# A change to a kernel

A Trainium2 kernel in raw Bass. Each change is traced through the code before it is run; then its result is given, and at the end why.

## The inputs

From the reference program:

~~~python
kernel_name = 'mk_audio_tower_d1_tok_audfeat1024_r4_acee5c'
~~~

The reference program's inputs, by name, type and shape:

~~~text
x: float32 [128, 125, 256]
L0_tok_Wv: float32 [256, 256]
L0_tok_bv: float32 [256]
L0_tok_Wo: float32 [256, 256]
L0_tok_bo: float32 [256]
L0_tok_decay_w: float32 [32]
L0_attn_log_dt: float32 [256]
L0_attn_log_A_real: float32 [256, 32]
L0_attn_A_imag: float32 [256, 32]
L0_attn_C: float32 [256, 32, 2]
L0_attn_D: float32 [256]
L0_ffn_rW1: float32 [256, 1024]
L0_ffn_rb1: float32 [1024]
L0_ffn_rW2: float32 [1024, 1024]
L0_ffn_rb2: float32 [1024]
L0_ffn_rW3: float32 [1024, 8]
L0_ffn_rb3: float32 [8]
L0_ffn_eW1: float32 [8, 256, 1024]
L0_ffn_eb1: float32 [8, 1024]
L0_ffn_eW2: float32 [8, 1024, 256]
L0_ffn_eb2: float32 [8, 256]
~~~

## The kernel

This version passes the check below. Parts that the changes do not touch are left out, as marked.

~~~python
from contextlib import ExitStack
import concourse.bass as bass
from concourse import mybir
F32 = mybir.dt.float32
F32R = mybir.dt.float32r
BF16 = mybir.dt.bfloat16
I32 = mybir.dt.int32
ALU = mybir.AluOpType
ACT = mybir.ActivationFunctionType
AX = mybir.AxisListType.X
P = 128
B, TIN, C = 128, 125, 256
T = TIN + 1
TAPS = 32
NM = 32
CC = C // P
HID = 1024
HC = HID // P
E = 8
CAP = int(T / E * 1.25)
SL = E * CAP
HSL = SL // 2
EPS = 1e-5
GB = 4
NG = B // GB
GT = GB * T
PAIRS = B // 2
STEP = 4
TURNS = PAIRS // STEP
LPAD = 256
HANKEL = 64
# ... lines 32 to 41 left out
def wait(eng, sem, value):
    if isinstance(value, int) and value <= 0:
        return
    eng.wait_ge(sem, value)
# ... lines 46 to 50 left out
    def __init__(self, eng, sem, base=0):
        self.eng, self.sem, self.base, self.n = eng, sem, base, 0
# ... lines 53 to 56 left out
def split(chain, eng, hi, lo, src):
    chain.step(eng.tensor_copy(hi, src))
    chain.step(eng.tensor_tensor(lo, src, hi.bitcast(F32), ALU.subtract))
def matmul3(pe, out, w_hi, w_lo, x_hi, x_lo, start, stop):
    pe.matmul(out, w_hi, x_hi, start=start, stop=False)
    pe.matmul(out, w_hi, x_lo, start=False, stop=False)
    return pe.matmul(out, w_lo, x_hi, start=False, stop=stop)
# ... lines 64 to 82 left out
def load_hankel(eng, scratch, hankel, i, s):
    n = HANKEL // HANKEL_SLOTS
    rows = bass.AP(scratch["kern"].tensor, (i * HANKEL + s * n) * LPAD, [[1, T], [LPAD, n], [1, P]])
    eng.dma_start(hankel["rows"][:, s * n:(s + 1) * n, :], rows).then_inc(hankel["loaded"][s], 16)
def phase_tokens(nc, A, scratch, xn, hankel):
    h1_dram, kern_dram, taps_dram = scratch["h1"], scratch["kern"], scratch["taps"]
    with ExitStack() as ctx:
        def sb(name, shape, dt=F32):
            return ctx.enter_context(nc.sbuf_tensor(name, shape, dt))
        def sem(name):
            return ctx.enter_context(nc.semaphore(name))
# ... lines 94 to 116 left out
        h1 = xn
# ... lines 118 to 123 left out
        far_space = ExitStack()
        def far(name, shape, dt=F32):
            return far_space.enter_context(nc.sbuf_tensor(name, shape, dt, side="right"))
# ... lines 127 to 150 left out
        hankel["rows"] = hankel["space"].enter_context(nc.sbuf_tensor("rows_in", [T, HANKEL, P], F32, side="right"))
        ps_s = [ctx.enter_context(nc.psum_tensor(f"ps_s{n}", [P, 512], F32)) for n in range(STEP)]
        ps_h = [ctx.enter_context(nc.psum_tensor(f"ps_h{n}", [P, 512], F32)) for n in range(STEP)]
# ... lines 154 to 186 left out
        def load_x(sp, u, k):
            for t in (slice(0, 112), slice(112, TIN)):
                sp.dma_start(x_in[t, k], A["x"][bass.ds(2 * u, 2), t].rearrange("b t c -> t b c"))\
                  .then_inc(x_loaded[k], 16)
        block = ctx.enter_context(nc.Block())
        @block.sync
        def _(sp):
            sp.dma_start(wo[:], A["L0_tok_Wo"].rearrange("(k p) n -> p k n", p=P)).then_inc(weights_in, 16)
            sp.dma_start(wv[:], A["L0_tok_Wv"].rearrange("(k p) n -> p k n", p=P)).then_inc(weights_in, 16)
            sp.dma_start(bo_row[:], A["L0_tok_bo"].rearrange("(a n) -> a n", a=1)).then_inc(weights_in, 16)
            sp.dma_start(tap_all[:], bass.AP(A["L0_tok_decay_w"].tensor, 0, [[0, P], [1, TAPS]]))\
# ... lines 198 to 216 left out
            for s in range(2):
                load_hankel(sp, scratch, hankel, 0, s)
            turn(TURNS, load=False)
            for s in range(2, HANKEL_SLOTS):
                load_hankel(sp, scratch, hankel, 0, s)
# ... lines 222 to 224 left out
        def _(pool):
# ... lines 226 to 254 left out
            m, at = 1, 0
            while m < NB:
# ... lines 257 to 263 left out
                cmul(pr[at][:], pi[at][:], zr[:], zi[:], zr[:], zi[:], q0[:, :, 0, :])
                zr, zi, at, m = pr[at], pi[at], 1 - at, 2 * m
# ... lines 266 to 268 left out
            while m < NA:
# ... lines 270 to 272 left out
                if 2 * m < NA:
                    cmul(pr[at][:], pi[at][:], zr[:], zi[:], zr[:], zi[:], q0[:, :, 0, :])
                    zr, zi, at = pr[at], pi[at], 1 - at
# ... lines 276 to 300 left out
        def _(act):
            act.dma_start(bv[:], A["L0_tok_bv"].rearrange("(c p) -> p c", p=P),
                          allow_slow_non_contiguous=True).then_inc(weights_in, 16)
            act.wait_ge(consts_made, 1)
            act.dma_start(tap_row[0:1, TIN - TAPS:TIN], A["L0_tok_decay_w"].rearrange("(a n) -> a n", a=1))\
# ... lines 306 to 310 left out
            act.dma_start(logs[:, 0:2], A["L0_attn_log_dt"].rearrange("(c p) -> p c", p=P),
                          allow_slow_non_contiguous=True).then_inc(modes_in, 16)
            act.dma_start(logs[:, 2:2 + CC * NM].rearrange("p (c n) -> p c n", c=CC),
                          A["L0_attn_log_A_real"].rearrange("(c p) n -> p c n", p=P)).then_inc(modes_in, 16)
            act.dma_start(a_im[:], A["L0_attn_A_imag"].rearrange("(c p) n -> p c n", p=P)).then_inc(modes_in, 16)
            act.dma_start(c_in[:], A["L0_attn_C"].rearrange("(c p) n r -> p c n r", p=P)).then_inc(modes_in, 16)
            act.dma_start(d_skip[:], A["L0_attn_D"].rearrange("(c p) -> p c", p=P),
                          allow_slow_non_contiguous=True).then_inc(modes_in, 16)
            def normalise(i, k):
                if k == 0:
                    wait_apart(act, norm_ready, i + 1, passed_act)
                for j in range(2):
                    n = 2 * k + j
                    b = xn[:, bass.ds(2 * (i * STEP + k) + j, 1), :].rearrange("p o c -> p (o c)")
                    act.activation(b, b, ACT.Identity, bias=shift[:, n:n + 1], scale=rstd[:, n:n + 1])\
                       .then_inc(norm_done, 1)
            def turn(i, conv=True, proj=True, norm=True):
# ... lines 328 to 333 left out
                for k in range(STEP + 1):
                    if norm and k < STEP:
                        wait_apart(act, h1_stored[k], 16 * (i - 1), passed_act)
                    if proj and k < STEP:
                        v = (i - 1) * STEP + k
                        wait_apart(act, proj_done, v + 1, passed_act)
                        act.copy(h1[:, bass.ds(2 * v, 2), :], ps_h[k][0:T, :].rearrange("p (b c) -> p b c", b=2))\
# ... lines 341 to 353 left out
        def _(dve):
# ... lines 355 to 373 left out
            for j in range(2):
                low = slice(PART, 2 * PART)
# ... lines 376 to 505 left out
def phase_states(nc, A, scratch, xn, hankel, raw1):
# ... lines 507 to 513 left out
    y_dram, rows_in, toep_loaded = scratch["y"], hankel["rows"], hankel["loaded"]
    with ExitStack() as ctx:
        toep = ctx.enter_context(nc.sbuf_tensor("toep", [T, UNITS * CH, T], F32))
        ps = [ctx.enter_context(nc.psum_tensor(f"ps_y{n}", [P, CH, P], F32)) for n in range(BANKS)]
        toep_ready = ctx.enter_context(nc.semaphore("toep_ready"))
        y_done = ctx.enter_context(nc.semaphore("y_done"))
        y_ready = ctx.enter_context(nc.semaphore("y_ready"))
        y_stored = ctx.enter_context(nc.semaphore("y_stored"))
        raw_in = ctx.enter_context(nc.semaphore("raw_in"))
        passed_dve = ctx.enter_context(nc.semaphore("b_passed_dve"))
        block = ctx.enter_context(nc.Block())
        @block.sync
        def _(sp):
            def turn(i):
                for s in range(SLOTS):
                    wait(sp, toep_ready, (i - 1) * SLOTS + s + 1)
                    load_hankel(sp, scratch, hankel, i, s)
            with sp.Fori(1, TURNS_B) as i:
                turn(i)
            sp.dma_start(raw1[:], A["L0_ffn_rW1"].rearrange("(k p) n -> p k n", p=P)).then_inc(raw_in, 16)
# ... lines 534 to 536 left out
        def _(dve):
            def turn(i):
                for s in range(SLOTS):
                    dve.wait_ge(toep_loaded[s], 16 * (i + 1))
                    wait_apart(dve, y_done, (i - 1) * UNITS + (s + 1) * LD, passed_dve)
                    h = slice(s * LD * CH, (s + 1) * LD * CH)
                    dve.tensor_copy(toep[:, h, :], rows_in[:, h, T - 1::-1]).then_inc(toep_ready, 1)
# ... lines 544 to 547 left out
        def _(pe):
            def turn(i):
                for n in range(UNITS):
                    if n % LD == 0:
                        pe.wait_ge(toep_ready, i * SLOTS + n // LD + 1)
                    wait(pe, y_ready, i * UNITS + n - BANKS + 1)
                    for c in range(CH):
                        h = (i * UNITS + n) * CH + c
                        last = pe.matmul(ps[n % BANKS][0:T, c, :], toep[:, n * CH + c, :], xn[:, :, bass.ds(h, 1)].rearrange("p b o -> p (b o)"),
                                         start=True, stop=True)
                    last.then_inc(y_done, 1)
            turn(0)
            with pe.Fori(1, TURNS_B) as i:
                turn(i)
        @block.scalar
        def _(act):
            def turn(i):
                for n in range(UNITS):
                    h = (i * UNITS + n) * CH
                    act.wait_ge(y_done, i * UNITS + n + 1)
                    act.copy(xn[:, :, bass.ds(h, CH)], ps[n % BANKS][0:T].rearrange("p h b -> p b h")).then_inc(y_ready, 1)
            turn(0)
            with act.Fori(1, TURNS_B // 2) as i:
                turn(i)
            act.wait_ge(y_ready, C // CH // 2)
            for n in range(4):
                b = slice(n * B // 4, (n + 1) * B // 4)
# ... lines 575 to 581 stand in the diff
    MM = 4
    with ExitStack() as ctx:
        def sb(name, shape, dt=F32, side="left"):
            return ctx.enter_context(nc.sbuf_tensor(name, shape, dt, side=side))
        def sem(name):
            return ctx.enter_context(nc.semaphore(name))
        a1_hi = sb("a1_hi", [P, HC, GT], F32R)
        a1_lo = sb("a1_lo", [P, HC, GT], F32R)
        w["w2_hi"] = sb("w2_hi", [P, HC, HID], F32R)
        w["w2_lo"] = sb("w2_lo", [P, HC, HID], F32R)
        x2_part = [sb(f"x2_part{n}", [T, GB, C], BF16) for n in range(3)]
        x2_rest = sb("x2_rest", [T, GB, C])
        rows = sb("rows", [P, CC, E, GB, CAP])
        onehot = sb("onehot", [T, GB * E, CAP], BF16)
        logT = sb("logT", [2 * E, GT])
        logit = sb("logit", [T, GB, E])
        ex = sb("ex", [T, GB, E])
        prob = sb("prob", [T, GB, E])
        key = sb("key", [T, GB, E])
        first = sb("first", [T, GB, E])
        rest = sb("rest", [T, GB, E])
        chosen = sb("chosen", [T, GB, E])
        chosen_bf = sb("chosen_bf", [T, GB * E], BF16)
        m1 = sb("m1", [T, GB])
        m2 = sb("m2", [T, GB])
        w["w1_hi"] = sb("w1_hi", [P, CC, HID], F32R)
        w["w1_lo"] = sb("w1_lo", [P, CC, HID], F32R)
        w["rb1"], w["rb2"], w["rb3"] = sb("rb1", [P, HC]), sb("rb2", [P, HC]), sb("rb3", [P, E])
        raw3 = sb("raw3", [P, HC, E])
        h1 = sb("c_h1", [T, GB, C])
        y = sb("c_y", [T, GB, C])
        h2 = sb("c_h2", [T, GB, C])
        x2 = sb("c_x2", [T, GB, C])
        stats = sb("c_stats", [T, GB, 6])
        mv = sb("c_mv", [T, GB, 2])
        var = sb("c_var", [T, GB])
        rstd = sb("c_rstd", [T, GB])
        newton = sb("c_newton", [T, GB])
        shift = sb("c_shift", [T, GB])
        xT_hi = sb("xT_hi", [P, CC, GT], F32R)
        xT_lo = sb("xT_lo", [P, CC, GT], F32R)
        a2_hi = sb("a2_hi", [P, HC, GT], F32R, side="right")
        a2_lo = sb("a2_lo", [P, HC, GT], F32R, side="right")
        w["w3"] = sb("w3", [P, HC, 2 * E], F32R, side="right")
        relu = sb("relu", [P, RELU, GT], side="right")
        ps_m = [ctx.enter_context(nc.psum_tensor(f"ps_m{n}", [P, 512], F32)) for n in range(MM)]
        ps_x = [ctx.enter_context(nc.psum_tensor(f"ps_x{n}", [P, 512], F32)) for n in range(3)]
        ps_l = ps_x[2]
        ps_r = ctx.enter_context(nc.psum_tensor("ps_r", [P, 512], F32))
        logit_ps = ps_r[0:T, 0:GB * 2 * E].rearrange("p (b e) -> p b e", b=GB)
        pos_ps = ps_r[0:T, GB * 2 * E:GB * 3 * E]
        h1_in = sem("c_h1_in")
        y_in = sem("c_y_in")
        h2_ready = sem("c_h2_ready")
        h2_stored = sem("c_h2_stored")
        stats_done = sem("c_stats_done")
        aggr_done = sem("c_aggr_done")
        prep_chain = sem("prep_chain")
        norm_ready = sem("c_norm_ready")
        norm_done = sem("c_norm_done")
        part0_ready = sem("part0_ready")
        rest_ready = sem("rest_ready")
        part1_ready = sem("part1_ready")
        part2_ready = sem("part2_ready")
        xT_done = sem("xT_done")
        xT_hi_ready = sem("xT_hi_ready")
        xT_ready = sem("xT_ready")
        tile_done = sem("tile_done")
        relu_done = sem("relu_done")
        hi_ready = sem("hi_ready")
        lo_ready = sem("lo_ready")
# ... lines 653 to 664 left out
        rows_stored = sem("rows_stored")
# ... lines 666 to 675 left out
        block = ctx.enter_context(nc.Block())
        LEFT = [slice(0, 4), slice(4, 16), slice(112, B), slice(16, 48), slice(48, 80), slice(80, 112)]
# ... lines 678 to 681 left out
        TILES = 2 * NT
# ... lines 683 to 687 left out
        def w2_low(eng, k):
            eng.wait_ge(hi_done, k + 2)
            eng.tensor_tensor(w["w2_lo"][:, k], raw["w2"][:, k], w["w2_hi"][:, k].bitcast(F32), ALU.subtract)\
               .then_inc(w2_ready, 1)
        def groups(eng, turn, before, after):
# ... lines 693 to 695 left out
            with eng.Fori(2, NG - 1) as g:
                turn(g)
            turn(NG - 1, prep=False)
            after()
        @block.sync
        def _(sp):
# ... lines 702 to 705 left out
            def store_h2(g):
                wait(sp, h2_ready, g + 1)
                sp.dma_start(h2_dram[:, bass.ds(g * GB, GB), :], h2[:]).then_inc(h2_stored, 16)
            def store_rows(g):
                wait(sp, rows_copied, PIECES * (g + 1))
                sp.dma_start(rows_dram[:, :, bass.ds(g * GB * CAP, GB * CAP)],
                             rows[:].rearrange("p c e b s -> p (c e) (b s)")).then_inc(rows_stored, 16)
            def store_left(n):
                sp.dma_start(y_dram[:, LEFT[n], P:C], y_left[:, LEFT[n], P:C]).then_inc(left_stored[n], 16)
# ... lines 715 to 718 left out
            sp.dma_start(y[:], y_dram[:, 0:GB, :]).then_inc(y_in, 16)
            sp.dma_start(raw3[:], A["L0_ffn_rW3"].rearrange("(k p) n -> p k n", p=P)).then_inc(small_in, 16)
            for name, dst in (("L0_ffn_rb1", w["rb1"]), ("L0_ffn_rb2", w["rb2"])):
                sp.dma_start(dst[:], A[name].rearrange("(k p) -> p k", p=P),
                             allow_slow_non_contiguous=True).then_inc(small_in, 16)
            sp.dma_start(w["rb3"][:], bass.AP(A["L0_ffn_rb3"].tensor, 0, [[0, P], [1, E]])).then_inc(small_in, 16)
            for n in range(2, len(LEFT)):
                store_left(n)
            for k in range(HC):
                sp.dma_start(raw["w2"][:, k], A["L0_ffn_rW2"][k * P:(k + 1) * P]).then_inc(raw2_in[k], 16)
            left_gone(sp, len(LEFT) - 1)
            store_h2(0)
            load(1)
            store_h2(1)
            load(2)
            def turn(g):
                store_rows(g - 1)
                store_h2(g + 1)
                load(g + 2)
            turn(1)
            with sp.Fori(2, NG - 2) as g:
                turn(g)
# ... lines 741 to 749 stand in the diff
            pool.memset(w["ident"][:], 0.0).then_inc(made, 1)
            pool.memset(w["earlier"][:], 1.0).then_inc(made, 1)
            pool.wait_ge(made, 1)
            pool.affine_select(out=w["ident"][:], in_=w["ident"][:], compare_op=ALU.not_equal, fill=1.0, base=0,
                               pattern=[[-1, P]], channel_multiplier=1).then_inc(consts_ready, 1)
            pool.wait_ge(made, 2)
            pool.affine_select(out=w["earlier"][:], in_=w["earlier"][:], compare_op=ALU.is_gt, fill=0.0, base=0,
                               pattern=[[1, T]], channel_multiplier=-1).then_inc(consts_ready, 1)
            pool.iota(w["rank"][:], pattern=[[0, GB], [-1, E]], base=E, channel_multiplier=0,
                      allow_small_or_imprecise_dtypes=True).then_inc(consts_ready, 1)
            pool.iota(w["slot_no"][:], pattern=[[0, GB * E], [1, CAP]], base=0, channel_multiplier=0,
                      allow_small_or_imprecise_dtypes=True).then_inc(consts_ready, 1)
            left_gone(pool, 5)
            for k in range(0, 6, 2):
                w2_low(pool, k)
        @block.scalar
        def _(act):
            def norm(g):
                wait(act, norm_ready, g + 1)
                wait(act, rest_ready, g)
                wait(act, xT_done, g)
                for b in range(GB):
                    act.activation(x2[:, b], h2[:, b], ACT.Identity, bias=shift[:, b:b + 1], scale=rstd[:, b:b + 1])\
                       .then_inc(norm_done, 1)
            def copy_xT(g):
                wait(act, xT_done, g + 1)
                for c in range(CC):
                    act.copy(xT_hi[:, c], ps_x[c][:, 0:GT]).then_inc(xT_hi_ready, 1)
            def relus(g, layer, tiles):
                bias = w["rb1"] if layer == 0 else w["rb2"]
                for t in tiles:
                    n = g * TILES + layer * NT + t
                    act.wait_ge(tile_done, n + 1)
                    wait(act, lo_ready, n - RELU + 1)
                    act.activation(relu[:, t % RELU], ps_m[t % MM][:, 0:GT], ACT.Relu,
                                   bias=bias[:, t:t + 1]).then_inc(relu_done, 1)
            def copy_logT(g):
                wait(act, logT_done, g + 1)
                act.copy(logT[:], ps_l[0:2 * E, 0:GT]).then_inc(logT_copied, 1)
# ... lines 789 to 791 left out
            def copy_rows(g):
                wait(act, rows_done, g + 1)
                wait(act, rows_stored, 16 * g)
                for n in range(PIECES):
                    act.copy(rows[:, n // GB, :, n % GB, :], bank_of(n).rearrange("p (e s) -> p e s", e=E))\
                       .then_inc(rows_copied, 1)
            def part0(g):
                wait(act, rows_done, g)
                wait(act, norm_done, GB * (g + 1))
                act.copy(x2_part[0][:], x2[:]).then_inc(part0_ready, 1)
            def part1(g):
                wait(act, rest_ready, g + 1)
                act.copy(x2_part[1][:], x2_rest[:]).then_inc(part1_ready, 1)
            def turn(g, route=True, prep=True):
                if route:
                    relus(g, 0, range(NT))
                    copy_logT(g - 1)
                else:
# ... lines 810 to 817 left out
                    act.copy(w["w3"][:, :, 0:E], raw3[:]).then_inc(hi_done, 1)
# ... lines 819 to 834 left out
            def w2_high(chunks):
                for k in chunks:
                    act.wait_ge(raw2_in[k], 16)
                    act.copy(w["w2_hi"][:, k], raw["w2"][:, k]).then_inc(hi_done, 1)
            def before():
                left_gone(act, 2)
                act.copy(w["w1_hi"][:], raw["w1"][:]).then_inc(hi_done, 1)
# ... lines 842 to 845 left out
            def after():
                copy_logT(NG - 1)
                exps(NG - 1)
                copy_rows(NG - 1)
            groups(act, turn, before, after)
        @block.vector
        def _(dve):
            def stats_of(g):
                wait(dve, h1_in, 16 * (g + 1))
                wait(dve, y_in, 16 * (g + 1))
                wait(dve, h2_stored, 16 * g)
# ... lines 857 to 874 left out
            def splits(g, layer, tiles):
                hi, lo = (a1_hi, a1_lo) if layer == 0 else (a2_hi, a2_lo)
                for t in tiles:
                    n = g * TILES + layer * NT + t
# ... lines 879 to 881 left out
                    dve.tensor_copy(hi[:, t], relu[:, t % RELU]).then_inc(hi_ready, 1)
                    dve.wait_ge(hi_ready, n + 1)
                    dve.tensor_tensor(lo[:, t], relu[:, t % RELU], hi[:, t].bitcast(F32), ALU.subtract)\
                       .then_inc(lo_ready, 1)
            def rest_of_x2(g):
                wait(dve, part0_ready, g + 1)
                wait(dve, part2_ready, g)
                dve.tensor_tensor(x2_rest[:], x2[:], x2_part[0][:], ALU.subtract).then_inc(rest_ready, 1)
# ... lines 890 to 894 left out
            def best(ch, scores, mask):
                ch.step(dve.tensor_reduce(m1[:], scores, AX, ALU.max))
                ch.step(dve.tensor_tensor(key[:], scores, over_e(m1), ALU.is_equal))
                ch.step(dve.tensor_tensor(key[:], key[:], w["rank"][0:T], ALU.mult))
                ch.step(dve.tensor_reduce(m2[:], key[:], AX, ALU.max))
                ch.step(dve.tensor_tensor(mask, key[:], over_e(m2), ALU.is_equal))
            def choose(g):
                ch = Chain(dve, route_chain, g * ROUTE_STEPS)
                wait(dve, logit_done, g + 1)
                bias = w["rb3"][0:T, :].rearrange("p (o e) -> p o e", o=1).to_broadcast((T, GB, E))
# ... lines 905 to 917 left out
                dve.tensor_tensor(gate[:, bass.ds(g * GB * E, GB * E)].rearrange("p (b e) -> p b e", b=GB),
                                  prob[:], chosen[:], ALU.mult)
                assert ch.n == ROUTE_STEPS - 1
            def slots(g):
                at = place[:, bass.ds(g * GB * E, GB * E)]
                wait(dve, pos_done, g + 1)
                dve.tensor_scalar(key[:], chosen[:], -1000.0, 1000.0, ALU.mult, ALU.add).then_inc(route_chain, 1)
                dve.wait_ge(route_chain, (g + 1) * ROUTE_STEPS)
                dve.tensor_tensor(at, pos_ps, key[:].rearrange("p b e -> p (b e)"), ALU.add)\
# ... lines 927 to 929 left out
                dve.tensor_tensor(onehot[:], w["slot_no"][0:T],
                                  at.rearrange("p (n o) -> p n o", o=1).to_broadcast((T, GB * E, CAP)),
                                  ALU.is_equal).then_inc(onehot_ready, 1)
            def turn(g, route=True, prep=True):
                if not route:
                    left_gone(dve, 3)
                splits(g, 0, range(NT))
# ... lines 937 to 962 left out
            def before():
                stats_of(0)
                dve.wait_ge(hi_done, 1)
                dve.tensor_tensor(w["w1_lo"][:], raw["w1"][:], w["w1_hi"][:].bitcast(F32), ALU.subtract)\
                   .then_inc(w1_ready, 1)
                split_xT(0)
            def after():
                choose(NG - 1)
                slots(NG - 1)
            groups(dve, turn, before, after)
        @block.tensor
        def _(pe):
# ... lines 975 to 983 left out
            def layer(g, n_layer, tiles):
                w_hi, w_lo = (w["w1_hi"], w["w1_lo"]) if n_layer == 0 else (w["w2_hi"], w["w2_lo"])
                x_hi, x_lo = (xT_hi, xT_lo) if n_layer == 0 else (a1_hi, a1_lo)
                chunks = CC if n_layer == 0 else HC
                for t in tiles:
                    n = g * TILES + n_layer * NT + t
# ... lines 990 to 992 left out
                    for k in range(chunks):
                        if n_layer == 1 and t == 0:
                            wait(pe, lo_ready, g * TILES + k + 1)
                        o = slice(t * P, (t + 1) * P)
                        last = matmul3(pe, ps_m[t % MM][:, 0:GT], w_hi[:, k, o], w_lo[:, k, o], x_hi[:, k], x_lo[:, k],
                                       k == 0, k == chunks - 1)
                    last.then_inc(tile_done, 1)
            def logits(g):
                if isinstance(g, int) and g == 0:
                    pe.wait_ge(w3_ready, 1)
                wait(pe, lo_ready, (g + 1) * TILES)
# ... lines 1004 to 1028 left out
            def turn(g, route=True, prep=True):
                layer(g, 0, range(NT))
                if route:
                    logits(g - 1)
                else:
                    pe.wait_ge(w2_ready, HC)
                    pe.wait_ge(consts_ready, 4)
                layer(g, 1, [0])
                if route:
                    transpose_logits(g - 1)
                layer(g, 1, [1, 2])
                if route:
                    positions(g - 1)
                layer(g, 1, [3])
                if route:
                    gather(g - 1)
                layer(g, 1, [4, 5])
                if prep:
                    transpose_x2(g + 1)
                layer(g, 1, [6, 7])
            def before():
                pe.wait_ge(consts_ready, 1)
                transpose_x2(0)
                pe.wait_ge(w1_ready, 1)
            def after():
                logits(NG - 1)
                transpose_logits(NG - 1)
# ... lines 1056 to 1067 stand in the diff
        return min(SPT, CAP - j * SPT)
    with ExitStack() as ctx:
        def sb(name, shape, dt=F32):
# ... lines 1071 to 1092 stand in the diff
        b1_done = sem("b1_done")
# ... lines 1094 to 1100 stand in the diff
        x_ready = sem("d_x_ready")
        tile_done = sem("d_tile_done")
        relu_done = sem("d_relu_done")
        hi_ready = sem("d_hi_ready")
        lo_ready = sem("d_lo_ready")
        out_done = sem("d_out_done")
# ... lines 1107 to 1113 stand in the diff
        def in_turns(eng, turn):
            turn(0, first=True)
            with eng.Fori(1, E // 2 - 1) as i:
                turn(i)
            turn(E // 2 - 1, last=True)
        def first_tile(c):
            return rows[:, c].rearrange("p (b s) -> p s b", s=CAP)[:, 0:SPT, :]
        def before(e, j):
            return (e, j - 1) if j else (e - 1, TPE - 1)
        @block.sync
        def _(sp):
            def load_w(e):
                wait(sp, w_ready, 2 * e)
                sp.dma_start(w1_raw[:], A["L0_ffn_eW1"][bass.ds(e, 1)].rearrange("e (k p) n -> p (e k) n", p=P))\
                  .then_inc(w_in, 16)
                sp.dma_start(w2_raw[:], A["L0_ffn_eW2"][bass.ds(e, 1)].rearrange("e (k p) n -> p (e k) n", p=P))\
                  .then_inc(w_in, 16)
            def load_b2(e, q):
                sp.dma_start(b2[:, q], A["L0_ffn_eb2"][bass.ds(e, 1)].to_broadcast((P, C))).then_inc(b2_in[q], 16)
            def load_rows(e):
                wait(sp, x_ready, TPE * e)
                sp.dma_start(rows[:], rows_dram.rearrange("p (c e) n -> p c e n", c=CC)[:, :, bass.ds(e, 1), :]
                             .rearrange("p c o n -> p c (o n)")).then_inc(rows_in, 16)
            def store(e, j):
                for r in range(slots_of(j)):
# ... lines 1139 to 1149 stand in the diff
                    for j in range(TPE):
                        if j == 0:
                            wait(sp, out_ready, (e - 1) * CAP)
                            load_b2(e, q)
                            if not (last and q == 1):
                                load_w(e + 1)
                        if not (first and q == 0 and j == 0):
                            store(*before(e, j))
                        if j == 3 and not (last and q == 1):
                            load_rows(e + 1)
            in_turns(sp, turn)
            store(E - 1, TPE - 1)
            for r in range(SPT):
                sp.wait_ge(out_stored[r], 16 * E * (TPE if r < slots_of(TPE - 1) else TPE - 1))
        @block.gpsimd
        def _(pool):
            def split_w(e, q):
                wait(pool, w_in, 32 * e)
                wait_apart(pool, out_done, (e - 1) * CAP, passed_pool)
                pool.tensor_copy(w1_hi[q][:], w1_raw[:]).then_inc(w_hi_done, 1)
                pool.tensor_copy(w2_hi[q][:], w2_raw[:]).then_inc(w_hi_done, 1)
                wait(pool, w_hi_done, 2 * e)
                pool.tensor_tensor(w1_lo[q][:], w1_raw[:], w1_hi[q][:].bitcast(F32), ALU.subtract).then_inc(w_ready, 1)
                pool.tensor_tensor(w2_lo[q][:], w2_raw[:], w2_hi[q][:].bitcast(F32), ALU.subtract).then_inc(w_ready, 1)
# ... lines 1174 to 1180 stand in the diff
                s = (q * TPE + j) % 2
                for c in range(CC):
                    src = rows[:, c].rearrange("p (b s) -> p s b", s=CAP)[:, j * SPT:j * SPT + n, :]
                    hi = x_hi[s][:, c, 0:n * B].rearrange("p (s b) -> p s b", s=n)
                    pool.tensor_copy(hi, src).then_inc(x_hi_done, 1)
                wait(pool, x_hi_done, CC * (e * TPE + j))
                for c in range(CC):
                    src = rows[:, c].rearrange("p (b s) -> p s b", s=CAP)[:, j * SPT:j * SPT + n, :]
                    hi = x_hi[s][:, c, 0:n * B].rearrange("p (s b) -> p s b", s=n)
                    lo = x_lo[s][:, c, 0:n * B].rearrange("p (s b) -> p s b", s=n)
                    ins = pool.tensor_tensor(lo, src, hi.bitcast(F32), ALU.subtract)
                ins.then_inc(x_ready, 1)
            def turn(i, first=False, last=False):
                for q in range(2):
                    for j in range(TPE):
                        if not (first and q == 0 and j == 0):
                            split_x(2 * i + q, j, q)
                        if j == 2 and not (last and q == 1):
                            split_w(2 * i + q + 1, 1 - q)
            in_turns(pool, turn)
# ... lines 1201 to 1214 stand in the diff
                for q in range(2):
                    for j in range(TPE):
                        e, n = 2 * i + q, slots_of(j) * B
                        for t in range(HC):
                            m = (e * TPE + j) * HC + t
                            act.wait_ge(tile_done, m + 1)
                            wait_apart(act, lo_ready, m - RELU + 1, passed_act)
                            act.activation(relu[:, t % RELU, 0:n], ps_m[t % MM][:, 0:n], ACT.Relu,
                                           bias=b1[:, bass.ds(e * HC + t, 1)]).then_inc(relu_done, 1)
            in_turns(act, turn)
        @block.vector
        def _(dve):
            def splits(e, j, q):
                n, s = slots_of(j) * B, (q * TPE + j) % 2
                for t in range(HC):
                    m = (e * TPE + j) * HC + t
                    dve.wait_ge(relu_done, m + 1)
                    dve.tensor_copy(a_hi[s][:, t, 0:n], relu[:, t % RELU, 0:n]).then_inc(hi_ready, 1)
                    dve.wait_ge(hi_ready, m + 1)
                    dve.tensor_tensor(a_lo[s][:, t, 0:n], relu[:, t % RELU, 0:n], a_hi[s][:, t, 0:n].bitcast(F32),
                                      ALU.subtract).then_inc(lo_ready, 1)
            def add_bias(e, j, q):
                if j == 0:
                    wait(dve, b2_in[q], 16 * (e // 2 + 1) if isinstance(e, int) else 8 * (e - q) + 16)
                for r in range(slots_of(j)):
                    wait(dve, out_done, e * CAP + j * SPT + r + 1)
                    wait(dve, out_stored[r], 16 * (e * (TPE if r < slots_of(TPE - 1) else TPE - 1) + j))
                    dve.tensor_tensor(out[:, r], ps_o[r][:, 0:C], b2[:, q], ALU.add).then_inc(out_ready, 1)
# ... lines 1243 to 1249 left out
            for c in range(CC):
                dve.wait_ge(first_hi, c + 1)
                ins = dve.tensor_tensor(w1_lo[0][:, c], w1_raw[:, c], w1_hi[0][:, c].bitcast(F32), ALU.subtract)
            ins.then_inc(w_ready, 1)
            for c in range(CC):
                dve.wait_ge(first_hi, CC + c + 1)
                ins = dve.tensor_tensor(x_lo[0][:, c].rearrange("p (s b) -> p s b", s=SPT), first_tile(c),
                                        x_hi[0][:, c].rearrange("p (s b) -> p s b", s=SPT).bitcast(F32), ALU.subtract)
            ins.then_inc(x_ready, 1)
            dve.wait_ge(first_hi, 2 * CC + 1)
            dve.tensor_tensor(w2_lo[0][:], w2_raw[:], w2_hi[0][:].bitcast(F32), ALU.subtract).then_inc(w_ready, 1)
# ... lines 1261 to 1263 left out
        def _(pe):
            pe.wait_ge(b1_in, 16)
            pe.transpose(ps_m[0][:, 0:E * HC], b1_rows[:], w["ident"][0:E * HC, 0:E * HC]).then_inc(b1_done, 1)
            pe.wait_ge(b1_ready, 1)
            def layer1(e, j, q):
                n, s = slots_of(j) * B, (q * TPE + j) % 2
# ... lines 1270 to 1272 left out
                for t in range(HC):
                    m = (e * TPE + j) * HC + t
                    wait(pe, relu_done, m - MM + 1)
                    for k in range(CC):
                        o = slice(t * P, (t + 1) * P)
                        last = matmul3(pe, ps_m[t % MM][:, 0:n], w1_hi[q][:, k, o], w1_lo[q][:, k, o],
                                       x_hi[s][:, k, 0:n], x_lo[s][:, k, 0:n], k == 0, k == CC - 1)
                    last.then_inc(tile_done, 1)
            def layer2(e, j, q):
# ... lines 1282 to 1285 left out
                for r in range(slots_of(j)):
                    here = e * CAP + j * SPT + r
                    past = here - SPT if j or r >= slots_of(TPE - 1) else here - slots_of(TPE - 1)
                    if j == 0 and r >= slots_of(TPE - 1):
                        past = here - slots_of(TPE - 1) - SPT
                    wait(pe, out_ready, past + 1)
                    rows_at = slice(r * B, (r + 1) * B)
                    for k in range(HC):
                        last = matmul3(pe, ps_o[r][:, 0:C], a_hi[s][:, k, rows_at], a_lo[s][:, k, rows_at],
                                       w2_hi[q][:, k], w2_lo[q][:, k], k == 0, k == HC - 1)
# ... lines 1296 to 1305 left out
def phase_combine(nc, scratch, w, place, gate, result):
    h2_dram, slots_dram = scratch["h2"], scratch["slots"]
    STEP_E = 4
    TURNS_E = NG // STEP_E
    with ExitStack() as ctx:
        def sb(name, shape, dt=F32):
            return ctx.enter_context(nc.sbuf_tensor(name, shape, dt))
        def sem(name):
            return ctx.enter_context(nc.semaphore(name))
        hot = sb("e_hot", [T, STEP_E, GB * E, CAP])
        mix = sb("e_mix", [T, STEP_E, GB * E, CAP])
# ... lines 1317 to 1320 left out
        ps_t = [[ctx.enter_context(nc.psum_tensor(f"ps_t{n}{h}", [P, 512], F32)) for h in range(2)] for n in range(2)]
        ps_c = [[ctx.enter_context(nc.psum_tensor(f"ps_c{n}{h}", [P, 512], F32)) for h in range(2)] for n in range(2)]
# ... lines 1323 to 1331 left out
        block = ctx.enter_context(nc.Block())
# ... lines 1333 to 1339 left out
        def _(sp):
            def load(g, k):
                for h in range(2):
                    for r in (slice(0, 64), slice(64, HSL)):
                        rows = slots_dram[h * HSL + r.start:h * HSL + r.stop, bass.ds(g * GB, GB), :]
                        sp.dma_start(slots[r, k, h], rows.rearrange("s b c -> s (b c)")).then_inc(slots_in[k], 16)
# ... lines 1346 to 1362 left out
        def _(pool):
            def turn(i):
                for k in range(STEP_E):
# ... lines 1366 to 1368 left out
                    over = (T, GB * E, CAP)
                    wait(pool, hot_done, g + 1)
                    pool.tensor_tensor(mix[:, k], hot[:, k],
                                       gate[:, span].rearrange("p (n o) -> p n o", o=1).to_broadcast(over),
# ... lines 1373 to 1377 left out
        def _(pe):
            def turn(i, mix=True, mixing=True):
                for k in range(STEP_E):
                    if mix:
# ... lines 1382 to 1384 left out
                        for h in range(2):
                            for b in range(GB):
                                at = mix_at(k, b, h)
                                last = pe.transpose(ps_t[k % 2][h][0:HSL, b * T:(b + 1) * T], at, w["ident"][0:T, 0:T])
# ... lines 1389 to 1404 left out
        def _(act):
            def turn(i):
                for k in range(STEP_E):
# ... lines 1408 to 1410 left out
                    for h in range(2):
                        act.copy(mixT[:, k, h], ps_t[k % 2][h][0:HSL, 0:GT]).then_inc(mixT_ready, 1)
# ... lines 1413 to 1416 left out
        def _(dve):
            def hot_of(g, k):
                wait(dve, mix_ready, g - STEP_E + 1)
                at = place[:, bass.ds(g * GB * E, GB * E)].rearrange("p (n o) -> p n o", o=1)
                dve.tensor_tensor(hot[:, k], w["slot_no"][0:T], at.to_broadcast((T, GB * E, CAP)),
# ... lines 1422 to 1443 left out
def build(nc, A, result):
    scratch = {
        "taps": nc.dram_tensor("taps_scratch", (1, LPAD), F32).ap(),
        "kern": nc.dram_tensor("kern_scratch", (C, LPAD), F32).ap(),
        "h1": nc.dram_tensor("h1_scratch", (T, B, C), F32).ap(),
        "y": nc.dram_tensor("y_scratch", (T, B, C), F32).ap(),
        "h2": nc.dram_tensor("h2_scratch", (T, B, C), F32).ap(),
        "rows": nc.dram_tensor("rows_scratch", (P, CC * E, B * CAP), F32).ap(),
        "slots": nc.dram_tensor("slots_scratch", (SL, B, C), F32).ap(),
    }
    with ExitStack() as ctx:
        def sb(name, shape, dt=F32):
            return ctx.enter_context(nc.sbuf_tensor(name, shape, dt))
        far_space = ExitStack()
        hankel = {"space": far_space, "loaded": [ctx.enter_context(nc.semaphore(f"toep_loaded{n}"))
                                                 for n in range(HANKEL_SLOTS)]}
        with nc.sbuf_tensor("xn", [T, B, C], F32) as xn:
            phase_tokens(nc, A, scratch, xn, hankel)
            raw1 = far_space.enter_context(nc.sbuf_tensor("raw_w1", [P, CC, HID], F32, side="right"))
            phase_states(nc, A, scratch, xn, hankel, raw1)
        far_space.close()
        with nc.sbuf_tensor("raw_w2", [P, HC, HID], F32, side="right") as raw2:
            raw = {"w1": raw1, "w2": raw2}
        place = sb("place", [T, B * E])
# ... lines 1468 to 1475 stand in the diff
        "L0_ffn_rb2", "L0_ffn_rW3", "L0_ffn_rb3", "L0_ffn_eW1", "L0_ffn_eb1", "L0_ffn_eW2", "L0_ffn_eb2"]
def kernel(**inputs):
    import numpy as _np
    import concourse.bacc as _bacc
    from concourse.bass_utils import run_bass_kernel_spmd as _run
    nc = _bacc.Bacc("TRN2", target_bir_lowering=False, num_devices=1)
    arrays, args = {}, {}
    for name in _INS:
        a = _np.ascontiguousarray(inputs[name])
        arrays[f"in_{name}"] = a
        args[name] = nc.dram_tensor(f"in_{name}", a.shape, mybir.dt.from_np(a.dtype), kind="ExternalInput").ap()
    result = nc.dram_tensor("result", (B, T, C), F32, kind="ExternalOutput").ap()
    build(nc, args, result)
    r = _run(nc, [arrays], core_ids=[0])
    return r.results[0]["result"]
~~~

## The check

Each version is built for the chip and then run in the instruction-level simulator with its race detector on. The run must end, and the outputs must be finite and agree with the reference within bounds. A version can fail by a data race, a semaphore race, a deadlock, NaN or inf, wrong values, a read of memory that it has not written, or a refusal by the build. The simulator fills memory that was never written with NaN and refuses most reads of bytes that still belong to an earlier tile.

## Change 1, to the kernel above

~~~diff
--- before.py
+++ after.py
@@ -575,7 +575,7 @@
                 act.dma_start(y_dram[:, b, 0:P], xn[:, b, 0:P]).then_inc(y_stored, 16)
             with act.Fori(TURNS_B // 2, TURNS_B) as i:
                 turn(i)
-def phase_router(nc, A, scratch, w, raw, y_left, place, gate):
+def phase_router(nc, A, scratch, w, raw, y_left, place, gate, d):
     h1_dram, y_dram, h2_dram, rows_dram = scratch["h1"], scratch["y"], scratch["h2"], scratch["rows"]
     NT = HC
     RELU = 4
@@ -741,9 +741,20 @@
             store_rows(NG - 3)
             store_h2(NG - 1)
             store_rows(NG - 2)
+            sp.wait_ge(h2_stored, 16 * NG)
+            sp.wait_ge(rest_ready, NG)
+            sp.wait_ge(tile_done, (NG - 1) * TILES + NT)
+            sp.dma_start(d["w1_raw"][:], A["L0_ffn_eW1"][0].rearrange("(k p) n -> p k n", p=P)).then_inc(d["first_in"], 16)
+            sp.dma_start(d["w2_raw"][:], A["L0_ffn_eW2"][0].rearrange("(k p) n -> p k n", p=P)).then_inc(d["first_in"], 16)
+            sp.wait_ge(rows_stored, 16 * (NG - 1))
+            def load_rows(at):
+                src = rows_dram.rearrange("p (c e) n -> p c e n", c=CC)[:, :, 0, at]
+                return sp.dma_start(d["rows"][:, :, at], src)
+            load_rows(slice(0, (B - GB) * CAP)).then_inc(d["first_in"], 16)
             store_rows(NG - 1)
-            sp.wait_ge(h2_stored, 16 * NG)
             sp.wait_ge(rows_stored, 16 * NG)
+            load_rows(slice((B - GB) * CAP, B * CAP)).then_inc(d["first_rows_in"], 16)
+            sp.wait_ge(d["first_in"], 48)
         @block.gpsimd
         def _(pool):
             left_gone(pool, 1)
@@ -1056,12 +1067,35 @@
                 positions(NG - 1)
                 gather(NG - 1)
             groups(pe, turn, before, after)
-def phase_experts(nc, A, scratch, w):
+SPT = 4
+RELU_D = 4
+def expert_buffers(nc, ctx):
+    def sb(name, shape, dt=F32):
+        return ctx.enter_context(nc.sbuf_tensor(name, shape, dt))
+    n = SPT * B
+    return {
+        "w1_hi": [sb(f"d_w1_hi{q}", [P, CC, HID], F32R) for q in range(2)],
+        "w1_lo": [sb(f"d_w1_lo{q}", [P, CC, HID], F32R) for q in range(2)],
+        "w2_hi": [sb(f"d_w2_hi{q}", [P, HC, C], F32R) for q in range(2)],
+        "w2_lo": [sb(f"d_w2_lo{q}", [P, HC, C], F32R) for q in range(2)],
+        "a_hi": [sb(f"d_a_hi{q}", [P, HC, n], F32R) for q in range(2)],
+        "out": sb("d_out", [P, SPT, C]),
+        "x_hi": [sb(f"d_x_hi{q}", [P, CC, n], F32R) for q in range(2)],
+        "b2": sb("d_b2", [P, 2, C]),
+        "b1_rows": sb("b1_rows", [E * HC, P]),
+        "b1": sb("d_b1", [P, E * HC]),
+        "x_lo": [sb(f"d_x_lo{q}", [P, CC, n], F32R) for q in range(2)],
+        "w1_raw": sb("w1_raw", [P, CC, HID]),
+        "w2_raw": sb("w2_raw", [P, HC, C]),
+        "rows": sb("d_rows", [P, CC, B * CAP]),
+        "a_lo": [sb(f"d_a_lo{q}", [P, HC, n], F32R) for q in range(2)],
+        "relu": sb("d_relu", [P, RELU_D, n]),
+    }
+def phase_experts(nc, A, scratch, w, d):
     rows_dram, out_dram = scratch["rows"], scratch["slots"]
-    SPT = 4
     TPE = -(-CAP // SPT)
     MM = 4
-    RELU = 4
+    RELU = RELU_D
     N = SPT * B
     assert B == P and N == 512
     def slots_of(j):
@@ -1071,22 +1105,10 @@
             return ctx.enter_context(nc.sbuf_tensor(name, shape, dt))
         def sem(name):
             return ctx.enter_context(nc.semaphore(name))
-        w1_raw = sb("w1_raw", [P, CC, HID])
-        w2_raw = sb("w2_raw", [P, HC, C])
-        w1_hi = [sb(f"d_w1_hi{n}", [P, CC, HID], F32R) for n in range(2)]
-        w1_lo = [sb(f"d_w1_lo{n}", [P, CC, HID], F32R) for n in range(2)]
-        w2_hi = [sb(f"d_w2_hi{n}", [P, HC, C], F32R) for n in range(2)]
-        w2_lo = [sb(f"d_w2_lo{n}", [P, HC, C], F32R) for n in range(2)]
-        rows = sb("d_rows", [P, CC, B * CAP])
-        x_hi = [sb(f"d_x_hi{n}", [P, CC, N], F32R) for n in range(2)]
-        x_lo = [sb(f"d_x_lo{n}", [P, CC, N], F32R) for n in range(2)]
-        a_hi = [sb(f"d_a_hi{n}", [P, HC, N], F32R) for n in range(2)]
-        a_lo = [sb(f"d_a_lo{n}", [P, HC, N], F32R) for n in range(2)]
-        relu = sb("d_relu", [P, RELU, N])
-        out = sb("d_out", [P, SPT, C])
-        b1_rows = sb("b1_rows", [E * HC, P])
-        b1 = sb("d_b1", [P, E * HC])
-        b2 = sb("d_b2", [P, 2, C])
+        w1_raw, w2_raw, rows = d["w1_raw"], d["w2_raw"], d["rows"]
+        w1_hi, w1_lo, w2_hi, w2_lo = d["w1_hi"], d["w1_lo"], d["w2_hi"], d["w2_lo"]
+        x_hi, x_lo, a_hi, a_lo, relu, out = d["x_hi"], d["x_lo"], d["a_hi"], d["a_lo"], d["relu"], d["out"]
+        b1_rows, b1, b2 = d["b1_rows"], d["b1"], d["b2"]
         ps_m = [ctx.enter_context(nc.psum_tensor(f"ps_d{n}", [P, 512], F32)) for n in range(MM)]
         ps_o = [ctx.enter_context(nc.psum_tensor(f"ps_o{n}", [P, 512], F32)) for n in range(SPT)]
         b1_in = sem("b1_in")
@@ -1094,7 +1116,7 @@
         b1_ready = sem("b1_ready")
         w_in = sem("d_w_in")
         b2_in = [sem(f"b2_in{n}") for n in range(2)]
-        rows_in = sem("d_rows_in")
+        first_rows_in, rows_in = d["first_rows_in"], sem("d_rows_in")
         w_hi_done = sem("w_hi_done")
         w_ready = sem("d_w_ready")
         x_hi_done = sem("x_hi_done")
@@ -1107,7 +1129,6 @@
         out_ready = sem("d_out_ready")
         passed_act = sem("d_passed_act")
         passed_pool = sem("d_passed_pool")
-        first_in = [sem(f"d_first_in{n}") for n in range(CC + 1)]
         first_hi = sem("d_first_hi")
         out_stored = [sem(f"d_out_stored{n}") for n in range(SPT)]
         block = ctx.enter_context(nc.Block())
@@ -1139,11 +1160,7 @@
                     wait(sp, out_ready, e * CAP + j * SPT + r + 1)
                     sp.dma_start(out_dram[bass.ds(e * CAP + j * SPT + r, 1)].rearrange("o b c -> b (o c)"), out[:, r])\
                       .then_inc(out_stored[r], 16)
-            for c in range(CC):
-                sp.dma_start(w1_raw[:, c], A["L0_ffn_eW1"][0, c * P:(c + 1) * P]).then_inc(first_in[c], 16)
             sp.dma_start(b1_rows[:], A["L0_ffn_eb1"].rearrange("e (k p) -> (e k) p", p=P)).then_inc(b1_in, 16)
-            load_rows(0)
-            sp.dma_start(w2_raw[:], A["L0_ffn_eW2"][0].rearrange("(k p) n -> p k n", p=P)).then_inc(first_in[CC], 16)
             def turn(i, first=False, last=False):
                 for q in range(2):
                     e = 2 * i + q
@@ -1174,7 +1191,7 @@
             def split_x(e, j, q):
                 n = slots_of(j)
                 if j == 0:
-                    wait(pool, rows_in, 16 * (e + 1))
+                    wait(pool, rows_in, 16 * e)
                 elif isinstance(e, int) and e == 0 and j == 1:
                     pool.wait_ge(x_ready, 1)
                 wait_apart(pool, tile_done, HC * (e * TPE + j - 1), passed_pool)
@@ -1201,14 +1218,12 @@
         @block.scalar
         def _(act):
             for c in range(CC):
-                act.wait_ge(first_in[c], 16)
                 act.copy(w1_hi[0][:, c], w1_raw[:, c]).then_inc(first_hi, 1)
+            act.wait_ge(first_rows_in, 16)
+            for c in range(CC):
+                act.copy(x_hi[0][:, c].rearrange("p (s b) -> p s b", s=SPT), first_tile(c)).then_inc(first_hi, 1)
             act.wait_ge(b1_done, 1)
             act.copy(b1[:], ps_m[0][:, 0:E * HC]).then_inc(b1_ready, 1)
-            act.wait_ge(rows_in, 16)
-            for c in range(CC):
-                act.copy(x_hi[0][:, c].rearrange("p (s b) -> p s b", s=SPT), first_tile(c)).then_inc(first_hi, 1)
-            act.wait_ge(first_in[CC], 16)
             act.copy(w2_hi[0][:], w2_raw[:]).then_inc(first_hi, 1)
             act.wait_ge(b1_ready, 1)
             def turn(i, first=False, last=False):
@@ -1468,8 +1483,11 @@
         gate = sb("gate", [T, B * E])
         w = {"ident": sb("ident", [P, P]), "earlier": sb("earlier", [T, T], BF16),
              "slot_no": sb("slot_no", [P, GB * E, CAP]), "rank": sb("rank", [P, GB, E])}
-        phase_router(nc, A, scratch, w, raw, xn, place, gate)
-        phase_experts(nc, A, scratch, w)
+        with ExitStack() as space:
+            d = expert_buffers(nc, space)
+        d |= {n: ctx.enter_context(nc.semaphore(f"d_{n}")) for n in ("first_in", "first_rows_in")}
+        phase_router(nc, A, scratch, w, raw, xn, place, gate, d)
+        phase_experts(nc, A, scratch, w, d)
         phase_combine(nc, scratch, w, place, gate, result)
 _INS = ["x", "L0_tok_Wv", "L0_tok_bv", "L0_tok_Wo", "L0_tok_bo", "L0_tok_decay_w", "L0_attn_log_dt",
         "L0_attn_log_A_real", "L0_attn_A_imag", "L0_attn_C", "L0_attn_D", "L0_ffn_rW1", "L0_ffn_rb1", "L0_ffn_rW2",
~~~

### Trace

1. The hunks, in order.
 - `phase_router` gains the parameter `d`.
 - The SP tail of the router gains waits on `rest_ready`, `tile_done` and `rows_stored`, and its wait on `h2_stored` moves ahead of them. It gains DMAs into `d["w1_raw"]`, `d["w2_raw"]` and `d["rows"]` (two pieces), on `first_in` and `first_rows_in`.
 - `expert_buffers` lists the expert tensors in a new order. `phase_experts` takes them from `d`.
 - `rows_in` loses its first use, the `first_in` list goes, and SP's first loads in the expert block go.
 - `split_x` waits for `16 * e`.
 - The ACT prologue is reordered.
 - `build` allocates `d` in an `ExitStack` that closes at once, then creates two semaphores in `ctx`.

2. Sizes. CAP = int(19.6875) = 19 and GT = 504. After `with ExitStack() as space` closes, the addresses in `d` are free, and `phase_router` allocates its left-side tensors from the same base. Call that base 0 (place, gate, ident, earlier, slot_no and rank lie below it, about 11520 bytes).

3. Expert offsets in bytes per partition.
 - w1_hi and w1_lo end at 32768, w2_hi and w2_lo at 65536, a_hi at 98304, out at 102400.
 - x_hi ends at 110592, b2 at 112640, b1_rows at 113152, b1 at 113408, x_lo at 121600.
 - w1_raw is 121600–129792, w2_raw 129792–137984, rows 137984–157440 (2·128·19·4 = 19456).
 - a_lo ends at 190208, relu at 198400.
 Total with the base: 198400 + 4096 + 4096 + 512 + 252 + 2432 + 128 = 209916, under about 212,800. It is the same set of tensors as before, so space does not stop the build.

4. Router offsets.
 - a1_hi and a1_lo end at 32256; w2_hi and w2_lo at 97792.
 - x2_part ends at 103936, x2_rest at 108032, rows at 112896, onehot at 114112, logT at 116128.
 - Seven [T, GB, E] tensors end at 117024 and chosen_bf at 117088. m1 and m2 end at 117120, or 117152 if each is padded to 32 bytes.
 - w1_hi then ends at 125344 and w1_lo at 133536 (padded figures).
 - rb1 is 133536–133568, rb2 133568–133600, rb3 133600–133632, raw3 to 133888, c_h1 to 137984.
 - c_y ends at 142080, c_h2 at 146176, c_x2 at 150272, the small statistics at 150496, xT_hi at 154528, xT_lo at 158560.
 Without padding everything from w1_hi on moves down by 32 bytes, slightly more after the statistics. The right-side tensors take 16128 + 16128 + 512 + 8064 = 40832 and start near 172160 absolute. The expert rows end at 168960 absolute, clear of them.

5. Is `w1_raw` (121600–129792) free when written? It covers parts of the router's w1_hi and w1_lo. Their last reader is `layer(NG - 1, 0, ...)`. `sp.wait_ge(tile_done, (NG - 1) * TILES + NT)`, with NG = 32 and TILES = 16, is 504, the last layer-0 tile of group 31. TensorE matmuls complete in program order and the increment sits on the last matmul. That piece is safe.

6. Is `w2_raw` (129792–137984) free? It covers the tail of w1_lo, then rb1, rb2, rb3, raw3 and c_h1. w1_lo closes by the same 504. For c_h1, h2 is stored only after `h2_ready`, and `h2_stored` 16·32 is awaited; the summing lines are left out, but the store depends on them. raw3 is read once, early, by `act.copy(w["w3"][:, :, 0:E], raw3[:])`.

7. Who still reads rb2? `relus` uses `bias = w["rb1"] if layer == 0 else w["rb2"]` and reads `bias[:, t:t + 1]` for every layer-1 tile. For group 31 these are tile_done values 505 to 512. SP's latest gates are `store_rows(30)`, `h2_stored` 512, `rest_ready` 32 and `tile_done` 504. `store_rows(30)` waits for `rows_copied` of PIECES·31, which follows `gather(30)`, issued by PE after layer-1 tile 3 of group 31. `layer(g, 1, [4, 5])` and `[6, 7]` come after it. So when SP passes, tiles 4 to 7 may still await their ACT reads of rb2, and no SP wait names `relu_done` or `lo_ready` at 512.

8. Could another wait cover it indirectly? `rest_ready` 32 follows part0 of group 31, which ACT issues in turn 31 before the relu of layer-1 tile 4, so it says nothing about the relus of tiles 4 to 7. `h2_stored` is for groups prepared ahead. `tile_done` 504 is before layer 1. None reaches the last relus.

9. rb3 is later still. `choose(NG - 1)` runs in DVE's `after()` behind `logit_done` 32, hence behind `logits(31)`, which itself waits for `lo_ready` 512. It builds `bias` from `w["rb3"][0:T, :]`; the consuming line is among those left out, but a bias formed there serves that function. `w2_raw` at relative bytes 3808–3840 lands on rb3. SP does not wait for `logit_done` or `route_chain` before the w2_raw DMA; `store_rows(31)` does depend on them, but is issued afterwards. Write against read is unordered, and in time the 1 MiB load (a few microseconds) probably finishes within the remaining layer-1 tiles, 24 matmuls each.

10. The remaining destinations. Expert rows (137984–157440) cover c_y, c_h2, c_x2, the statistics, xT_hi and most of xT_lo. c_y and c_h2 close by `h2_stored` 512 and the normalisation behind `rest_ready` 32; c_x2 by `rest_ready`, whose DVE read follows ACT's part0 copy; the PE transpose reads are of c_x2 too and close by 504, since they precede layer 0. xT closes by 504, since its splits precede layer 0.

11. DRAM rows. The first piece reads columns 0 to 124·19 after `rows_stored` 16·31; `store_rows(31)` writes the last 76 columns, disjoint. The second piece follows `rows_stored` 16·32.

12. Semaphores. `first_in` gets 16·3 = 48, awaited in full. ACT waits 16 on `first_rows_in` before `first_tile`. Pool's first `split_x(0, 1, 0)` waits `x_ready` 1, behind ACT and DVE. For e = 1, `rows_in` 16 matches `load_rows(1)` as its first increment, and `w_in` 32 still matches. `first_hi` keeps the order 2, 2, 1. PE's b1 transpose needs only `b1_in`. No cycle appears.

13. Weighing. The overlay of `w2_raw` on rb2 and rb3 has no ordering wait, and the overlap stands with or without padding. A race detector should report it on the last group. The forecast is a data race between SP's w2_raw DMA and ACT's or DVE's bias reads.

Verdict before the run: it fails with a data race (chance of passing: 6 in 100).

### Result

The version failed with a data race.

~~~text
RaceCondition: Single-core race (core 0)
READ(rb2) without proper synchronization with prior op WRITE(w2_raw) that updates d_first_in to 32, but this READ only waited on d_first_in >= 0. The prior op is SDMA packets on HWDGE queue of SP (qSPDynamicHW) engines 0,1,2,3,4,5,6,7,8,9,10,11,12,13,14,15 (#375 on engine 0).
Prior Instruction I-2740 :  SP DMACopy out=[dt.float32@w2_raw_set:[[2048, 128], [256, 8], [1, 256]]] in=[dt.float32@in_L0_ffn_eW2_set:[[256, 128], [32768, 8], [1, 256]]] queue=qSPDynamicHW mode=Copy oob_is_err=True cce_op=AluOpType.bypass single_packet=False ant_dge_precooked=True  update:S[d_first_in]+=16
Current Instruction I-3142 : ACT Activation wait:S[lo_ready]>=505 out=[dt.float32@relu_set:[[2016, 128], [1, 504]]] in=[dt.float32@ps_m0_set:[[512, 128], [1, 504]], dt.float32@rb2_set+4:[[8, 128], [1, 1]], 1, 0] func=ActivationFunctionType.Relu  update:S[relu_done]++1
~~~

## Trying a fix

Step 7 found it: the SP DMA into `w2_raw` (`d_first_in` to 32) overlays `rb2`, which ACT's layer-1 relu still reads at `lo_ready` 505, tile index 508. Step 9's `rb3` and layer 0's `rb1` share the slip. All three need bytes outside the prefetched ranges.

~~~diff
--- before.py
+++ after.py
@@ -607,5 +607,4 @@
         w["w1_hi"] = sb("w1_hi", [P, CC, HID], F32R)
         w["w1_lo"] = sb("w1_lo", [P, CC, HID], F32R)
-        w["rb1"], w["rb2"], w["rb3"] = sb("rb1", [P, HC]), sb("rb2", [P, HC]), sb("rb3", [P, E])
         raw3 = sb("raw3", [P, HC, E])
         h1 = sb("c_h1", [T, GB, C])
@@ -621,4 +620,5 @@
         xT_hi = sb("xT_hi", [P, CC, GT], F32R)
         xT_lo = sb("xT_lo", [P, CC, GT], F32R)
+        w["rb1"], w["rb2"], w["rb3"] = sb("rb1", [P, HC]), sb("rb2", [P, HC]), sb("rb3", [P, E])
         a2_hi = sb("a2_hi", [P, HC, GT], F32R, side="right")
         a2_lo = sb("a2_lo", [P, HC, GT], F32R, side="right")
~~~

The three biases move to about 158464–158560, past the expert rows' end at 157440 and below the right-side tensors; the total is unchanged. The tensors from `raw3` on slide down 96 bytes, so `w2_raw` also touches the start of `c_y`, which `h2_stored` 512 closes. No moved tensor reaches the old `xn` bytes, which end at 131072 absolute. The remaining risk is a second race on a statistics tensor whose last reader is left out. Chance of passing: 86 in 100.

The patched version passed the check.

The run confirms that the patched layout passes; it was not run on a chip. The patch cures the fault and gives up no overlap. The moved biases clear `rows` by about 1 KiB, which no assert guards. The closing of `c_y` by `h2_stored` 512 rests on the left-out summing lines. With the statistics counted in full, the biases stand at 158496–158592, or 158400–158496 without padding. The try's "layer 0's `rb1` share the slip" is false, so `rb1` did not need to move: `store_rows(NG - 2)` follows `gather(30)`, and layer 1 before it waited for `lo_ready` 504, so those reads were over.

## Why change 1 failed

The deciding rule, shown by code and message, is that when two tensors share bytes, the last access to the old one must be ordered before the overwrite; here that access is a read. Before the change, SP issued the first expert loads in the block of `phase_experts`, after the router's block had ended. The Trainium skill's architecture page calls unsynced concurrent access to the same memory a real hazard: if the DMA lands first, expert weights act as biases on a chip (not run).

The trace in hindsight. The forecast was right, and by the reported cause. Step 7 decided it: "tiles 4 to 7 may still await their ACT reads of rb2". Step 4 has a slip: "the small statistics at 150496". The six tensors take 96 + 32 + 64 = 192 bytes, or 256 if padded, so with its padded figures 150528, then 154560 and 158592 for `xT_hi` and `xT_lo`; no verdict changes. The placement doubt is settled: `rb2` does overlap `w2_raw`. Step 9's `rb3` race is likely but unreported, and rests partly on the left-out line that uses `bias`; the patched version moves `rb3` as well. Step 6's closing of `c_h1` leans on left-out summing lines. Its "raw3 is read once" is unsupported: the printed copy fills only columns `0:E` of `w["w3"]`, which has `2 * E`, so a left-out line probably reads `raw3` again for the low half. `logits(0)` waits for `w3_ready`, so such a read would very likely be long over as well.

To carry over. When a later phase's buffers are laid over an earlier phase's and prefetched before that phase ends, list every tensor under each destination, small biases included, and find what orders the overwrite after its last access, read or write, in the last loop trip.
